# A change to a kernel

A Trainium2 kernel in raw Bass. Each change is traced through the code before it is run; then its result is given, and at the end why.

## The kernel

This version passes the check below. Parts that the changes do not touch are left out, as marked.

~~~python
from contextlib import ExitStack
import concourse.bass as bass
from concourse import mybir
F32 = mybir.dt.float32
F32R = mybir.dt.float32r
I32 = mybir.dt.int32
ALU = mybir.AluOpType
ACT = mybir.ActivationFunctionType
AX_X = mybir.AxisListType.X
P = 128
BANK = 512
NEG_INF = -1e30
def cond_resid_kernel(nc, x, fside, shared_gate, prompt_type, Wg, Wu, Wd, Sg, Su, Sd, W1, b1, v, out):
    B, S, D = x.shape
    E, _, F = Wg.shape
    A = W1.shape[1]
    KD = D // P
    NT = S // BANK
    NJ = S // P
    NEXP = E + 1
    TILES = 4
    STEPS = NEXP * F // (P * TILES)
    HALVES = F // (P * TILES)
    UNITS = TILES * NT
    UB = STEPS * UNITS
# ... lines 26 to 34 stand in the diff
    with ExitStack() as ctx:
        def sb(name, shape, dt=F32):
            return ctx.enter_context(nc.sbuf_tensor(name, shape, dt))
        def bank(name):
            return ctx.enter_context(nc.psum_tensor(name, [P, BANK], F32))
        def sem(name):
            return ctx.enter_context(nc.semaphore(name))
        x_nat = sb("x_nat", [P, B, NJ, D])
        xT = sb("xT", [P, B, KD, S])
        xT_hi = sb("xT_hi", [P, B, KD, S], F32R)
        xT_lo = sb("xT_lo", [P, B, KD, S], F32R)
        raw_gu = sb("raw_gu", [P, NSLOT, 2 * KD, SW])
        raw_d = sb("raw_d", [P, NSLOT, SLOT, D])
        wgu_hi = sb("wgu_hi", [P, TILES, 2 * KD, P], F32R)
        wgu_lo = sb("wgu_lo", [P, TILES, 2 * KD, P], F32R)
        wd_hi = sb("wd_hi", [P, TILES, D], F32R)
        wd_lo = sb("wd_lo", [P, TILES, D], F32R)
        gate_silu = sb("gate_silu", [P, 2, BANK])
        h = sb("h", [P, 2, BANK])
        h_hi = sb("h_hi", [P, HS, BANK], F32R)
        h_lo = sb("h_lo", [P, HS, BANK], F32R)
# ... lines 56 to 63 left out
        w_before = sb("w_before", [P, B])
        w_after = sb("w_after", [P, B])
        w_self = sb("w_self", [P, B])
        f_before = sb("f_before", [P, B])
        f_after = sb("f_after", [P, B])
        f_self = sb("f_self", [P, B])
        W1_sb = sb("W1_sb", [P, KD, A])
        b1_sb = sb("b1_sb", [A, 1])
        v_sb = sb("v_sb", [A, 1])
        v_rep = sb("v_rep", [A, P])
        ones = sb("ones", [P, P])
        zero = sb("zero", [P, 1])
        ident = sb("ident", [P, P])
        before = sb("before", [P, P])
        after = sb("after", [P, P])
# ... lines 79 to 82 left out
        blk_mask = sb("blk_mask", [NJ, B, S])
        cnt_rest = sb("cnt_rest", [P, B])
        cnt_slope = sb("cnt_slope", [P, B])
        cnt = sb("cnt", [P, B, NJ])
        attnT = sb("attnT", [A, B, S])
        score = sb("score", [P, B, S])
        score_self = sb("score_self", [P, B, S])
        max_before = sb("max_before", [P, B, S])
        qmax = sb("qmax", [P, B, S])
        score_col = sb("score_col", [P, B, NJ])
        blk_max = sb("blk_max", [P, B, NJ])
        blk_max_diag = sb("blk_max_diag", [NJ, B, NJ])
        blk_max_col = sb("blk_max_col", [NJ, B])
        e_blk = sb("e_blk", [P, B, NJ])
        e_diag = sb("e_diag", [P, B, NJ, NJ])
        carry = sb("carry", [NJ, B, S])
        blk_before, blk_after = (qmax[0:NJ, i, :].rearrange("i (j p) -> i j p", p=P) for i in range(2))
        probT = score_self[:].rearrange("p b (j q) -> p b j q", q=P)
        x1 = sb("x1", [P, B, NJ, XA])
        blk_sum = sb("blk_sum", [NJ, B, D + 1])
# ... lines 103 to 110 stand in the diff
        ones_ready = sem("ones_ready")
        ident_ready = sem("ident_ready")
        const_step = sem("const_step")
        gate_step = sem("gate_step")
        xT_done = sem("xT_done")
        xT_copied = sem("xT_copied")
        x_hi_done = sem("x_hi_done")
        x_split0 = sem("x_split0")
        x_hi1_done = sem("x_hi1_done")
        x_split1 = sem("x_split1")
        staged = [sem(f"staged{s}") for s in range(NSLOT)]
        gu_hi_done = sem("gu_hi_done")
        gu_split = sem("gu_split")
        d_hi_done = sem("d_hi_done")
        d_split = sem("d_split")
        gate_done = sem("gate_done")
        up_done = sem("up_done")
        silu_done = sem("silu_done")
        h_done = sem("h_done")
        h_hi_done = sem("h_hi_done")
        h_split = sem("h_split")
        down_done = sem("down_done")
        x1T_done = sem("x1T_done")
        attn_done = sem("attn_done")
        tanh_done = sem("tanh_done")
        x1_done = sem("x1_done")
# ... lines 137 to 143 stand in the diff
        e_done = sem("e_done")
        carry_arg = sem("carry_arg")
        carry_done = sem("carry_done")
# ... lines 147 to 171 stand in the diff
            def load_x(b, t):
                n = NJ // NT
                sp.dma_start(x_nat[:, b, t * n:(t + 1) * n, :], x_dram[b, t]).then_inc(x_loaded[b][t], 16)
            def load_slot(s, g, u, d, f0):
                for n, w in enumerate((g, u)):
                    sp.dma_start(raw_gu[:, s, n * KD:(n + 1) * KD, :],
                                 w[:, f0:f0 + SW].rearrange("(k p) f -> p k f", p=P)).then_inc(staged[s], 16)
                sp.dma_start(raw_d[:, s, :, :],
                             d[f0:f0 + SW, :].rearrange("(j p) d -> p j d", p=P)).then_inc(staged[s], 16)
            def load_expert(g, u, d, slot0, fresh=False):
# ... lines 182 to 195 left out
            with sp.Fori(1, E) as e:
                load_expert(Wg[e], Wu[e], Wd[e], e * per)
            load_expert(Sg, Su, Sd, E * per)
            with sp.Fori(0, E) as e:
                load_expert(Wg[e], Wu[e], Wd[e], e * per + NEXP * per)
            load_expert(Sg, Su, Sd, (NEXP + E) * per)
            for b in range(B):
                for t in range(NT):
                    n = NJ // NT
                    sp.wait_ge(out_done, b * NJ + (t + 1) * n)
                    sp.dma_start(out_dram[b, t], x_nat[:, b, t * n:(t + 1) * n, :]).then_inc(stored, 16)
            sp.wait_ge(stored, 16 * B * NT)
        @block.gpsimd
        def _(pool):
            steps = [0]
            def const(ins):
                steps[0] += 1
                ins.then_inc(const_step, 1)
                pool.wait_ge(const_step, steps[0])
            nc.gpsimd.memset(zero[:], 0.0).then_inc(ones_ready, 1)
            nc.gpsimd.memset(ones[:], 1.0).then_inc(ones_ready, 1)
            pool.wait_ge(ones_ready, 2)
            nc.gpsimd.affine_select(out=ident[:], in_=ones[:], compare_op=ALU.is_equal, fill=0.0, base=0,
                                    pattern=[[1, P]], channel_multiplier=-1).then_inc(ident_ready, 1)
            def split_tile(f, step, first=False):
                s, j = f // SLOT, f % SLOT
                n = step * TILES + f
                if j == 0:
                    pool.wait_ge(staged[s], (step + 1) * 3 * 16)
                gu = raw_gu[:, s, :, j * P:(j + 1) * P]
                if not first:
                    pool.wait_ge(up_done, (n - TILES + 1) * NT)
                nc.gpsimd.tensor_tensor(wgu_hi[:, f, :, :], gu,
                                        zero[:, 0:1].unsqueeze(2).broadcast_to([P, 2 * KD, P]), ALU.add).then_inc(gu_hi_done, 1)
                pool.wait_ge(gu_hi_done, n + 1)
                nc.gpsimd.tensor_tensor(wgu_lo[:, f, :, :], gu, wgu_hi[:, f, :, :].bitcast(F32),
                                        ALU.subtract).then_inc(gu_split, 1)
                if not first:
                    pool.wait_ge(down_done, (n - TILES + 1) * NT)
                nc.gpsimd.tensor_tensor(wd_hi[:, f, :], raw_d[:, s, j, :], zero[:, 0:1].broadcast_to([P, D]),
                                        ALU.add).then_inc(d_hi_done, 1)
                pool.wait_ge(d_hi_done, n + 1)
                nc.gpsimd.tensor_tensor(wd_lo[:, f, :], raw_d[:, s, j, :], wd_hi[:, f, :].bitcast(F32),
                                        ALU.subtract).then_inc(d_split, 1)
            for f in range(TILES):
                split_tile(f, 0, first=True)
            pool.wait_ge(xT_copied, 2 * KD * NT)
            for k in range(KD):
                for t in range(NT):
                    half = slice(t * BANK, (t + 1) * BANK)
                    nc.gpsimd.tensor_copy(xT_hi[:, 1, k, half], xT[:, 1, k, half]).then_inc(x_hi1_done, 1)
# ... lines 247 to 259 stand in the diff
                                              pattern=[[sign, NJ], [0, P]], channel_multiplier=-sign))
            const(nc.gpsimd.affine_select(out=eye[:], in_=ones[:, 0:NJ * NJ].rearrange("p (i j) -> p i j", j=NJ),
                                          compare_op=ALU.is_equal, fill=0.0, base=0,
                                          pattern=[[1, NJ], [-1, NJ]], channel_multiplier=0))
# ... lines 264 to 269 stand in the diff
            const(nc.gpsimd.tensor_scalar(is_pre[:], ptype[:], 0.0, None, ALU.is_equal))
            const(nc.gpsimd.tensor_scalar(is_post[:], ptype[:], 1.0, None, ALU.is_equal))
            const(nc.gpsimd.tensor_scalar(w_before[:], is_post[:], -1.0, 1.0, ALU.mult, ALU.add))
            const(nc.gpsimd.tensor_scalar(w_after[:], is_pre[:], -1.0, 1.0, ALU.mult, ALU.add))
            const(nc.gpsimd.tensor_tensor(w_self[:], is_pre[:], is_post[:], ALU.add))
            for flag, w in ((f_before, w_before), (f_after, w_after), (f_self, w_self)):
                const(nc.gpsimd.tensor_scalar(flag[:], w[:], 1.0, -NEG_INF, ALU.subtract, ALU.mult))
            const(nc.gpsimd.tensor_tensor(cnt_slope[:], w_before[:], w_after[:], ALU.subtract))
# ... lines 278 to 283 stand in the diff
                const(nc.gpsimd.tensor_scalar(mask[:, b, :], ident[:], w_self[:, one], None, ALU.mult))
# ... lines 285 to 304 stand in the diff
                                        ALU.subtract).then_inc(carry_arg, 1)
        @block.scalar
        def _(act):
            act.dma_start(probs[:], fside.unsqueeze(0).broadcast_to([P, B, E])).then_inc(gates_loaded, 16)
            act.dma_start(sg[:], shared_gate.unsqueeze(0).broadcast_to([P, B])).then_inc(gates_loaded, 16)
            act.dma_start(ptype_i[:], prompt_type.unsqueeze(0).broadcast_to([P, B])).then_inc(l1_loaded, 16)
            act.dma_start(W1_sb[:], W1.rearrange("(k p) a -> p k a", p=P)).then_inc(l1_loaded, 16)
            act.dma_start(b1_sb[:], b1.unsqueeze(1)).then_inc(l1_loaded, 16)
            act.dma_start(v_sb[:], v.unsqueeze(1)).then_inc(l1_loaded, 16)
            for b in range(B):
                for t in range(NT):
                    for k in range(KD):
# ... lines 317 to 371 stand in the diff
            nc.vector.tensor_scalar(sg_rest[:], sg[:], -1.0, 1.0, ALU.mult, ALU.add).then_inc(gate_step, 1)
            dve.wait_ge(gate_step, 1)
            for b in range(B):
                for n in range(HALVES):
                    nc.vector.tensor_scalar(gates[:, b, 0:E, n], probs[:, b, :], sg_rest[:, b:b + 1], None,
                                            ALU.mult).then_inc(gate_step, 1)
                    nc.vector.tensor_copy(gates[:, b, E:NEXP, n], sg[:, b:b + 1]).then_inc(gate_step, 1)
            gate_of = gates[:].rearrange("p b e n -> p (b e n)")
            for t in range(NT):
                for k in range(KD):
                    n = t * KD + k + 1
                    half = slice(t * BANK, (t + 1) * BANK)
                    dve.wait_ge(xT_copied, n)
                    nc.vector.tensor_copy(xT_hi[:, 0, k, half], xT[:, 0, k, half]).then_inc(x_hi_done, 1)
                    dve.wait_ge(x_hi_done, n)
# ... lines 387 to 475 stand in the diff
                n = NJ // NT
                for t in range(NT):
                    pe.wait_ge(x_loaded[b][t], 16)
                    for k in range(KD):
                        if b:
                            pe.wait_ge(xT_copied, ((b - 1) * NT + t) * KD + k + 1)
                        for j in range(n):
                            last = nc.tensor.transpose(acc[k][t][:, j * P:(j + 1) * P],
                                                       x_nat[:, b, t * n + j, k * P:(k + 1) * P], ident[:])
                        last.then_inc(xT_done, 1)
            def three_pass(ps, w_hi, w_lo, a_hi, a_lo, start, stop):
# ... lines 487 to 504 stand in the diff
                    pe.wait_ge(d_split, step * TILES + (f + 1))
# ... lines 506 to 623 stand in the diff
    import numpy as np
    import concourse.bacc as bacc
    from concourse.bass_utils import run_bass_kernel_spmd
    nc = bacc.Bacc("TRN2", target_bir_lowering=False, num_devices=1)
    arrays, args = {}, []
    for name in _INS:
        a = np.ascontiguousarray(inputs[name])
        arrays[f"in_{name}"] = a
        args.append(nc.dram_tensor(f"in_{name}", a.shape, mybir.dt.from_np(a.dtype), kind="ExternalInput").ap())
    args.append(nc.dram_tensor("out_x", inputs["x"].shape, F32, kind="ExternalOutput").ap())
    cond_resid_kernel(nc, *args)
    return run_bass_kernel_spmd(nc, [arrays], core_ids=[0]).results[0]["out_x"]
~~~

## The check

Each version is built for the chip and then run in the instruction-level simulator with its race detector on. The run must end, and the outputs must be finite and agree with the reference within bounds. A version can fail by a data race, a semaphore race, a deadlock, NaN or inf, wrong values, a read of memory that it has not written, or a refusal by the build. The simulator fills memory that was never written with NaN and refuses most reads of bytes that still belong to an earlier tile.

## Change 1, to the kernel above

~~~diff
--- before.py
+++ after.py
@@ -26,9 +26,11 @@
     SLOT = 2
     NSLOT = TILES // SLOT
     SW = SLOT * P
-    HS = 4
     LAG = 2
+    HS = LAG
+    LAST = UNITS + UNITS // 2
     JB = BANK // D
+    NB = NJ // JB
     XA = D + 4
     x_dram = x.rearrange("b (h j p) d -> b h p j d", p=P, j=NJ // NT)
     out_dram = out.rearrange("b (h j p) d -> b h p j d", p=P, j=NJ // NT)
@@ -103,8 +105,9 @@
         den = sb("den", [P, B, NJ])
         rden = sb("rden", [P, B, NJ])
         acc = [[bank(f"acc{d}{t}") for t in range(NT)] for d in range(KD)]
-        gate_ps = [bank(f"gate{i}") for i in range(2)]
-        up_ps = [bank(f"up{i}") for i in range(2)]
+        gate_ps = bank("gate_ps")
+        up_ps = bank("up_ps")
+        spare = [bank(f"spare{i}") for i in range(2)]
         x_loaded = [[sem(f"x_loaded{b}{t}") for t in range(NT)] for b in range(B)]
         gates_loaded = sem("gates_loaded")
         l1_loaded = sem("l1_loaded")
@@ -137,7 +140,7 @@
         x1_copied = sem("x1_copied")
         score_done = sem("score_done")
         score_copied = sem("score_copied")
-        self_done = sem("self_done")
+        self_copied = sem("self_copied")
         col_done = sem("col_done")
         col_copied = sem("col_copied")
         dve_l1 = sem("dve_l1")
@@ -147,25 +150,28 @@
         prob_done = sem("prob_done")
         sum_done = sem("sum_done")
         sum_copied = sem("sum_copied")
-        den_done = sem("den_done")
         pool_done = sem("pool_done")
         out_done = sem("out_done")
         stored = sem("stored")
+        MAXIMA = ("before0", "after0", "before", "after", "max1", "qmax", "parg")
+        BLOCKS = ("blkmax", "diag", "blkcol", "earg")
         DVE_L1 = {}
-        for b in range(B):
-            for s in ("before0", "before", "after0", "after", "max1", "qmax", "parg", "blkmax", "diag", "blkcol", "earg"):
-                DVE_L1[s, b] = len(DVE_L1) + 1
-        for b in range(B):
-            for s in ("ediag", "den", "rden"):
-                DVE_L1[s, b] = len(DVE_L1) + 1
+        def dve_steps(b, *names):
+            for name in names:
+                DVE_L1[name, b] = len(DVE_L1) + 1
+        HEAD = NB
+        dve_steps(0, *MAXIMA, *BLOCKS, "ediag")
+        dve_steps(0, *(f"{x}{j}" for j in range(HEAD) for x in ("den", "rden")))
+        dve_steps(1, *BLOCKS, *MAXIMA[:4], "ediag", *MAXIMA[4:])
+        dve_steps(0, *(f"{x}{j}" for j in range(HEAD, NJ) for x in ("den", "rden")))
+        dve_steps(1, *(f"{x}{j}" for j in range(NJ) for x in ("den", "rden")))
         CONST_STEPS = 2 + 4 + 1 + 2 + 1 + 1 + 6 + 3 + 3 + B * (2 + 4 + 3 + 2)
-        ATTN = [gate_ps[0], up_ps[0]]
-        X1 = [gate_ps[1], up_ps[1]]
-        SCORE = [[acc[b][t] for t in range(NT)] for b in range(B)]
-        COL = [ATTN[b][:, 0:NJ] for b in range(B)]
-        DEN = [ATTN[b][:, NJ:2 * NJ] for b in range(B)]
-        SUM = [X1[b][0:NJ, 0:D + 1] for b in range(B)]
-        POOLED = [acc[d][t] for d in range(KD) for t in range(NT)]
+        ATTN = spare
+        X1 = [spare[1], spare[0]]
+        SCORE = [spare, [gate_ps, up_ps]]
+        COL = spare[0][:, 0:NJ]
+        SUM = [ps[0:NJ, 0:D + 1] for ps in (gate_ps, up_ps)]
+        POOLED = [acc[d][t] for t in range(NT) for d in range(KD)]
         block = ctx.enter_context(nc.Block())
         @block.sync
         def _(sp):
@@ -247,13 +253,14 @@
                     pool.wait_ge(x_hi1_done, k * NT + t + 1)
                     nc.gpsimd.tensor_tensor(xT_lo[:, 1, k, half], xT[:, 1, k, half],
                                             xT_hi[:, 1, k, half].bitcast(F32), ALU.subtract).then_inc(x_split1, 1)
-            with pool.Fori(1, 2) as step:
-                for f in range(TILES):
-                    split_tile(f, step)
+            def split_steps(first, end):
+                with pool.Fori(first, end) as step:
+                    for f in range(TILES):
+                        split_tile(f, step)
+            split_steps(1, 2)
             for m, sign in ((before, 1), (after, -1)):
-                nc.gpsimd.affine_select(out=m[:], in_=ones[:], compare_op=ALU.is_gt, fill=0.0, base=0,
-                                        pattern=[[sign, P]], channel_multiplier=-sign).then_inc(const_step, 1)
-                steps[0] += 1
+                const(nc.gpsimd.affine_select(out=m[:], in_=ones[:], compare_op=ALU.is_gt, fill=0.0, base=0,
+                                              pattern=[[sign, P]], channel_multiplier=-sign))
             for m, sign in ((blk_before, 1), (blk_after, -1)):
                 const(nc.gpsimd.memset(m, 1.0))
                 const(nc.gpsimd.affine_select(out=m, in_=m, compare_op=ALU.is_gt, fill=0.0, base=0,
@@ -264,6 +271,7 @@
             const(nc.gpsimd.iota(pos_i[:], pattern=[[P, NJ]], base=0, channel_multiplier=1))
             const(nc.gpsimd.tensor_copy(pos[:], pos_i[:]))
             const(nc.gpsimd.memset(x1[:, :, :, D:XA], 1.0))
+            split_steps(2, 3)
             pool.wait_ge(l1_loaded, 4 * 16)
             const(nc.gpsimd.tensor_scalar(v_rep[:], ones[0:A, :], v_sb[:, 0:1], None, ALU.mult))
             const(nc.gpsimd.tensor_copy(ptype[:], ptype_i[:]))
@@ -278,6 +286,7 @@
             const(nc.gpsimd.tensor_scalar(cnt_rest[:], w_after[:], float(S - 1), None, ALU.mult))
             const(nc.gpsimd.tensor_tensor(cnt_rest[:], cnt_rest[:], w_self[:], ALU.add))
             for b in range(B):
+                split_steps(3 + b, 4 + b)
                 one = slice(b, b + 1)
                 const(nc.gpsimd.tensor_scalar(cnt[:, b, :], pos[:], cnt_slope[:, one], cnt_rest[:, one],
                                               ALU.mult, ALU.add))
@@ -285,20 +294,15 @@
                 for m, w in ((before, w_before), (after, w_after)):
                     const(nc.gpsimd.tensor_scalar(probT[:, b, 0, :], m[:], w[:, one], None, ALU.mult))
                     const(nc.gpsimd.tensor_tensor(mask[:, b, :], mask[:, b, :], probT[:, b, 0, :], ALU.add))
-                const(nc.gpsimd.tensor_scalar(blk_mask[:, b], blk_before.rearrange("i j p -> i (j p)"), w_before[0:NJ, one], None, ALU.mult))
+                const(nc.gpsimd.tensor_scalar(blk_mask[:, b], blk_before.rearrange("i j p -> i (j p)"),
+                                              w_before[0:NJ, one], None, ALU.mult))
                 const(nc.gpsimd.tensor_scalar(carry[:, b], blk_after.rearrange("i j p -> i (j p)"),
                                               w_after[0:NJ, one], None, ALU.mult))
                 const(nc.gpsimd.tensor_tensor(blk_mask[:, b], blk_mask[:, b], carry[:, b], ALU.add))
                 for m in (mask[:, b], blk_mask[:, b]):
                     const(nc.gpsimd.tensor_scalar(m, m, 1.0, -NEG_INF, ALU.subtract, ALU.mult))
             assert steps[0] == CONST_STEPS
-            with pool.Fori(2, B * STEPS) as step:
-                for f in range(TILES):
-                    split_tile(f, step)
-            for b in range(B):
-                pool.wait_ge(score_copied, NT * (b + 1))
-                nc.gpsimd.tensor_scalar(score_self[:, b, :], score[:, b, :], f_self[:, b:b + 1], None,
-                                        ALU.add).then_inc(self_done, 1)
+            split_steps(3 + B, B * STEPS)
             for b in range(B):
                 pool.wait_ge(dve_l1, DVE_L1["qmax", b])
                 nc.gpsimd.tensor_tensor(carry[:, b], blk_mask[:, b], qmax[0:NJ, b, :],
@@ -317,55 +321,78 @@
                         act.wait_ge(xT_done, (b * NT + t) * KD + k + 1)
                         nc.scalar.activation(xT[:, b, k, t * BANK:(t + 1) * BANK], acc[k][t][:],
                                              ACT.Copy).then_inc(xT_copied, 1)
-            with act.Fori(0, B * STEPS) as step:
-                for u in range(UNITS):
-                    act.wait_ge(gate_done, step * UNITS + (u + 1))
-                    nc.scalar.activation(gate_silu[:, u % 2, :], gate_ps[u % 2][:], ACT.Silu).then_inc(silu_done, 1)
+            def silu(u, step):
+                act.wait_ge(gate_done, step * UNITS + (u + 1))
+                nc.scalar.activation(gate_silu[:, u % 2, :], gate_ps[:], ACT.Silu).then_inc(silu_done, 1)
             def tanh(b):
                 for t in range(NT):
                     act.wait_ge(attn_done, b * NT + t + 1)
                     nc.scalar.activation(attnT[:, b, t * BANK:(t + 1) * BANK], ATTN[t][0:A, :], ACT.Tanh,
                                          bias=b1_sb[:, 0:1]).then_inc(tanh_done, 1)
-            def copy_x1(b):
-                for n in range(NJ // JB):
-                    act.wait_ge(x1_done, b * (NJ // JB) + n + 1)
+            def copy_score(b):
+                for t in range(NT):
+                    half = slice(t * BANK, (t + 1) * BANK)
+                    act.wait_ge(score_done, b * NT + t + 1)
+                    nc.scalar.activation(score[:, b, half], SCORE[b][t][:], ACT.Copy).then_inc(score_copied, 1)
+                for t in range(NT):
+                    half = slice(t * BANK, (t + 1) * BANK)
+                    nc.scalar.activation(score_self[:, b, half], SCORE[b][t][:], ACT.Identity,
+                                         bias=f_self[:, b:b + 1]).then_inc(self_copied, 1)
+            def copy_col(b):
+                act.wait_ge(col_done, b + 1)
+                nc.scalar.activation(score_col[:, b, :], COL, ACT.Copy).then_inc(col_copied, 1)
+            def copy_x1(b, *banks):
+                for n in banks:
+                    act.wait_ge(x1_done, b * NB + n + 1)
                     nc.scalar.activation(x1[:, b, n * JB:(n + 1) * JB, 0:D],
                                          X1[n % 2][:].rearrange("p (j d) -> p j d", d=D),
                                          ACT.Copy).then_inc(x1_copied, 1)
-            def copy_score(b):
-                for t in range(NT):
-                    act.wait_ge(score_done, b * NT + t + 1)
-                    nc.scalar.activation(score[:, b, t * BANK:(t + 1) * BANK], SCORE[b][t][:],
-                                         ACT.Copy).then_inc(score_copied, 1)
-            def copy_col(b):
-                act.wait_ge(col_done, b + 1)
-                nc.scalar.activation(score_col[:, b, :], COL[b], ACT.Copy).then_inc(col_copied, 1)
-            def exps(b):
+            def exp_blocks(b):
                 act.wait_ge(dve_l1, DVE_L1["earg", b])
                 nc.scalar.activation(e_blk[:, b, :], e_blk[:, b, :], ACT.Exp).then_inc(e_done, 1)
+            def copy_sum(b):
+                act.wait_ge(sum_done, b + 1)
+                nc.scalar.activation(blk_sum[:, b, :], SUM[b], ACT.Copy).then_inc(sum_copied, 1)
+            def exp_carry(b):
                 act.wait_ge(carry_arg, b + 1)
+                act.wait_ge(dve_l1, DVE_L1["blkcol", b])
                 nc.scalar.activation(carry[:, b, :], carry[:, b, :], ACT.Exp,
                                      bias=blk_max_col[:, b:b + 1]).then_inc(carry_done, 1)
+            def exp_probs(b):
                 act.wait_ge(dve_l1, DVE_L1["parg", b])
                 act.wait_ge(col_copied, b + 1)
                 for j in range(NJ):
                     nc.scalar.activation(probT[:, b, j, :], probT[:, b, j, :], ACT.Exp,
                                          bias=score_col[:, b, j:j + 1]).then_inc(prob_done, 1)
-            def copy_sum(b):
-                act.wait_ge(sum_done, b + 1)
-                nc.scalar.activation(blk_sum[:, b, :], SUM[b], ACT.Copy).then_inc(sum_copied, 1)
-            tanh(0)
-            copy_x1(0)
+            with act.Fori(0, B * STEPS - 2) as step:
+                for u in range(UNITS):
+                    silu(u, step)
+            for n in range(2 * UNITS):
+                silu(n % UNITS, B * STEPS - 2 + n // UNITS)
+                k = n - (2 * UNITS - LAST)
+                if k == 0:
+                    tanh(0)
+                elif k == 1:
+                    copy_score(0)
+                elif k == 2:
+                    copy_col(0)
+                elif k == 3:
+                    copy_x1(0, 0, 1)
+                elif k == 4:
+                    copy_x1(0, 2, 3)
+            exp_blocks(0)
+            exp_carry(0)
+            exp_probs(0)
+            copy_sum(0)
             tanh(1)
-            copy_score(0)
-            copy_x1(1)
             copy_score(1)
-            copy_col(0)
+            copy_x1(1, 0, 1)
             copy_col(1)
-            exps(0)
-            copy_sum(0)
-            exps(1)
+            copy_x1(1, 2, 3)
+            exp_blocks(1)
             copy_sum(1)
+            exp_carry(1)
+            exp_probs(1)
         @block.vector
         def _(dve):
             dve.wait_ge(gates_loaded, 2 * 16)
@@ -387,89 +414,131 @@
                     nc.vector.tensor_tensor(xT_lo[:, 0, k, half], xT[:, 0, k, half],
                                             xT_hi[:, 0, k, half].bitcast(F32), ALU.subtract).then_inc(x_split0, 1)
             dve.wait_ge(gate_step, 1 + 2 * B * HALVES)
-            for b in range(B):
-                with dve.Fori(b * STEPS, (b + 1) * STEPS) as step:
-                    for u in range(UNITS):
-                        n = step * UNITS + (u + 1)
-                        i, s = u % 2, u % HS
-                        dve.wait_ge(silu_done, n)
-                        dve.wait_ge(up_done, n)
-                        nc.vector.scalar_tensor_tensor(out=h[:, i, :], in0=gate_silu[:, i, :],
-                                                       scalar=gate_of[:, bass.ds(step, 1)], in1=up_ps[i][:],
-                                                       op0=ALU.mult, op1=ALU.mult).then_inc(h_done, 1)
-                        dve.wait_ge(h_done, n)
-                        nc.vector.tensor_copy(h_hi[:, s, :], h[:, i, :]).then_inc(h_hi_done, 1)
-                        dve.wait_ge(h_hi_done, n)
-                        nc.vector.tensor_tensor(h_lo[:, s, :], h[:, i, :], h_hi[:, s, :].bitcast(F32),
-                                                ALU.subtract).then_inc(h_split, 1)
+            def hidden(u, step):
+                n = step * UNITS + (u + 1)
+                i, s = u % 2, u % HS
+                dve.wait_ge(silu_done, n)
+                dve.wait_ge(up_done, n)
+                nc.vector.scalar_tensor_tensor(out=h[:, i, :], in0=gate_silu[:, i, :],
+                                               scalar=gate_of[:, bass.ds(step, 1)], in1=up_ps[:],
+                                               op0=ALU.mult, op1=ALU.mult).then_inc(h_done, 1)
+                dve.wait_ge(h_done, n)
+                nc.vector.tensor_copy(h_hi[:, s, :], h[:, i, :]).then_inc(h_hi_done, 1)
+                dve.wait_ge(h_hi_done, n)
+                nc.vector.tensor_tensor(h_lo[:, s, :], h[:, i, :], h_hi[:, s, :].bitcast(F32),
+                                        ALU.subtract).then_inc(h_split, 1)
+            def residual(b):
                 dve.wait_ge(down_done, (b + 1) * UB)
                 for t in range(NT):
                     for k in range(KD):
                         half = slice(t * BANK, (t + 1) * BANK)
                         nc.vector.tensor_tensor(xT[:, b, k, half], acc[k][t][:], xT[:, b, k, half],
                                                 ALU.add).then_inc(x1T_done, 1)
+            counted = [0]
             def step_done(name, b, ins):
+                counted[0] += 1
+                assert DVE_L1[name, b] == counted[0]
                 ins.then_inc(dve_l1, 1)
-                return DVE_L1[name, b]
             def after_step(name, b):
                 dve.wait_ge(dve_l1, DVE_L1[name, b])
-            def maxima(b):
-                one = slice(b, b + 1)
+            def max_ends(b):
+                step_done("before0", b, nc.vector.memset(max_before[:, b, 0:1], NEG_INF))
+                step_done("after0", b, nc.vector.memset(qmax[:, b, S - 1:S], NEG_INF))
+            def max_scan_before(b):
                 sc = score[:, b, :]
-                step_done("before0", b, nc.vector.memset(max_before[:, b, 0:1], NEG_INF))
                 dve.wait_ge(score_copied, NT * (b + 1))
                 step_done("before", b, nc.vector.tensor_tensor_scan(
                     max_before[:, b, 1:S], sc[:, 0:S - 1], sc[:, 0:S - 1], NEG_INF, ALU.max, ALU.max))
-                step_done("after0", b, nc.vector.memset(qmax[:, b, S - 1:S], NEG_INF))
+            def max_scan_after(b):
+                sc = score[:, b, :]
                 step_done("after", b, nc.vector.tensor_tensor_scan(
                     qmax[:, b, S - 2::-1], sc[:, S - 1:0:-1], sc[:, S - 1:0:-1], NEG_INF, ALU.max, ALU.max))
+            def max_join_before(b):
                 after_step("before", b)
-                dve.wait_ge(self_done, b + 1)
-                dve.wait_ge(const_step, CONST_STEPS)
+                dve.wait_ge(self_copied, NT * (b + 1))
                 step_done("max1", b, nc.vector.scalar_tensor_tensor(
-                    out=score_self[:, b, :], in0=max_before[:, b, :], scalar=f_before[:, one],
+                    out=score_self[:, b, :], in0=max_before[:, b, :], scalar=f_before[:, b:b + 1],
                     in1=score_self[:, b, :], op0=ALU.add, op1=ALU.max))
+            def max_join_after(b):
                 after_step("max1", b)
                 step_done("qmax", b, nc.vector.scalar_tensor_tensor(
-                    out=qmax[:, b, :], in0=qmax[:, b, :], scalar=f_after[:, one],
+                    out=qmax[:, b, :], in0=qmax[:, b, :], scalar=f_after[:, b:b + 1],
                     in1=score_self[:, b, :], op0=ALU.add, op1=ALU.max))
+            def prob_args(b):
                 after_step("qmax", b)
                 step_done("parg", b, nc.vector.tensor_tensor(
                     probT[:, b], mask[:, b, :].unsqueeze(1).broadcast_to([P, NJ, P]),
                     qmax[:, b, :].rearrange("p (j q) -> p j q", q=P), ALU.subtract))
+            def block_maxima(b):
+                dve.wait_ge(score_copied, NT * (b + 1))
                 step_done("blkmax", b, nc.vector.tensor_reduce(
-                    blk_max[:, b, :], sc.rearrange("p (j l) -> p j l", l=P), AX_X, ALU.max))
+                    blk_max[:, b, :], score[:, b, :].rearrange("p (j l) -> p j l", l=P), AX_X, ALU.max))
                 after_step("blkmax", b)
                 step_done("diag", b, nc.vector.tensor_tensor(
                     blk_max_diag[:, b, :], blk_max[0:NJ, b, :], ident[0:NJ, 0:NJ], ALU.mult))
                 after_step("diag", b)
                 step_done("blkcol", b, nc.vector.tensor_reduce(
-                    blk_max_col[:, one], blk_max_diag[:, b, :], AX_X, ALU.add))
+                    blk_max_col[:, b:b + 1], blk_max_diag[:, b, :], AX_X, ALU.add))
                 dve.wait_ge(col_copied, b + 1)
                 step_done("earg", b, nc.vector.tensor_tensor(
                     e_blk[:, b, :], score_col[:, b, :], blk_max[:, b, :], ALU.subtract))
-            def weights(b):
+            def block_weights(b):
                 dve.wait_ge(e_done, b + 1)
                 step_done("ediag", b, nc.vector.tensor_tensor(
                     e_diag[:, b], e_blk[:, b, :].unsqueeze(2).broadcast_to([P, NJ, NJ]), eye[:], ALU.mult))
-            def finish(b):
-                dve.wait_ge(den_done, b + 1)
-                step_done("den", b, nc.vector.tensor_tensor(den[:, b, :], DEN[b], cnt[:, b, :], ALU.mult))
-                after_step("den", b)
-                step_done("rden", b, nc.vector.reciprocal(rden[:, b, :], den[:, b, :]))
-                after_step("rden", b)
-                for j in range(NJ):
-                    dve.wait_ge(pool_done, b * NJ // JB + j // JB + 1)
-                    nc.vector.scalar_tensor_tensor(
-                        out=x_nat[:, b, j, :], in0=POOLED[j // JB][:, j % JB * D:(j % JB + 1) * D],
-                        scalar=rden[:, b, j:j + 1], in1=x1[:, b, j, 0:D], op0=ALU.mult,
-                        op1=ALU.add).then_inc(out_done, 1)
-            maxima(0)
-            maxima(1)
-            weights(0)
-            finish(0)
-            weights(1)
-            finish(1)
+            def finish(b, blocks):
+                for j in blocks:
+                    ps = POOLED[j % len(POOLED)]
+                    dve.wait_ge(pool_done, b * NJ + j + 1)
+                    step_done(f"den{j}", b, nc.vector.tensor_tensor(den[:, b, j:j + 1], ps[:, D:D + 1],
+                                                                    cnt[:, b, j:j + 1], ALU.mult))
+                    after_step(f"den{j}", b)
+                    step_done(f"rden{j}", b, nc.vector.reciprocal(rden[:, b, j:j + 1], den[:, b, j:j + 1]))
+                    after_step(f"rden{j}", b)
+                    nc.vector.scalar_tensor_tensor(out=x_nat[:, b, j, :], in0=ps[:, 0:D],
+                                                   scalar=rden[:, b, j:j + 1], in1=x1[:, b, j, 0:D],
+                                                   op0=ALU.mult, op1=ALU.add).then_inc(out_done, 1)
+            with dve.Fori(0, STEPS) as step:
+                for u in range(UNITS):
+                    hidden(u, step)
+            hidden(0, STEPS)
+            residual(0)
+            for u in range(1, UNITS):
+                hidden(u, STEPS)
+            with dve.Fori(STEPS + 1, B * STEPS - 2) as step:
+                for u in range(UNITS):
+                    hidden(u, step)
+            dve.wait_ge(const_step, CONST_STEPS)
+            for n in range(2 * UNITS):
+                hidden(n % UNITS, B * STEPS - 2 + n // UNITS)
+                k = n - (2 * UNITS - LAST)
+                if k == 1:
+                    max_ends(0)
+                elif k == 2:
+                    max_scan_before(0)
+                elif k == 3:
+                    max_scan_after(0)
+                elif k == 4:
+                    max_join_before(0)
+                elif k == 5:
+                    max_join_after(0)
+                elif k == 6:
+                    prob_args(0)
+                elif k == 7:
+                    block_maxima(0)
+            block_weights(0)
+            residual(1)
+            finish(0, range(HEAD))
+            block_maxima(1)
+            max_ends(1)
+            max_scan_before(1)
+            max_scan_after(1)
+            block_weights(1)
+            max_join_before(1)
+            max_join_after(1)
+            prob_args(1)
+            finish(0, range(HEAD, NJ))
+            finish(1, range(NJ))
         @block.tensor
         def _(pe):
             def transpose_x(b):
@@ -487,18 +556,25 @@
                 nc.tensor.matmul(ps, w_hi, a_hi, start=start, stop=False)
                 nc.tensor.matmul(ps, w_hi, a_lo, start=False, stop=False)
                 return nc.tensor.matmul(ps, w_lo, a_hi, start=False, stop=stop)
-            def gate_up(b, u, step):
+            def project(ps, w0, b, u, first=False):
                 f, t = u // NT, u % NT
                 half = slice(t * BANK, (t + 1) * BANK)
-                if t == 0:
-                    pe.wait_ge(gu_split, step * TILES + (f + 1))
-                if not (isinstance(step, int) and step * UNITS + u < 2):
-                    pe.wait_ge(h_done, step * UNITS + (u - 1))
-                for ps, w0, done in ((gate_ps[u % 2], 0, gate_done), (up_ps[u % 2], KD, up_done)):
-                    for k in range(KD):
-                        last = three_pass(ps[:], wgu_hi[:, f, w0 + k, :], wgu_lo[:, f, w0 + k, :],
-                                          xT_hi[:, b, k, half], xT_lo[:, b, k, half], k == 0, k == KD - 1)
-                    last.then_inc(done, 1)
+                for k in range(KD):
+                    if first:
+                        pe.wait_ge(x_split0, k + 1)
+                    mm = three_pass(ps[:], wgu_hi[:, f, w0 + k, :], wgu_lo[:, f, w0 + k, :],
+                                    xT_hi[:, b, k, half], xT_lo[:, b, k, half], k == 0, k == KD - 1)
+                return mm
+            def gate(b, u, step, first=False):
+                if u % NT == 0:
+                    pe.wait_ge(gu_split, step * TILES + (u // NT + 1))
+                if not first:
+                    pe.wait_ge(silu_done, step * UNITS + u)
+                project(gate_ps, 0, b, u, first).then_inc(gate_done, 1)
+            def up(b, u, step, first=False):
+                if not first:
+                    pe.wait_ge(h_done, step * UNITS + u)
+                project(up_ps, KD, b, u).then_inc(up_done, 1)
             def down(u, step, start=False, stop=False):
                 f, t = u // NT, u % NT
                 if t == 0:
@@ -506,118 +582,125 @@
                 pe.wait_ge(h_split, step * UNITS + (u + 1))
                 for d in range(KD):
                     cols = slice(d * P, (d + 1) * P)
-                    last = three_pass(acc[d][t][:], wd_hi[:, f, cols], wd_lo[:, f, cols],
-                                      h_hi[:, u % HS, :], h_lo[:, u % HS, :], start, stop)
-                last.then_inc(down_done, 1)
-            pe.wait_ge(ident_ready, 1)
-            transpose_x(0)
-            for b in range(B):
-                s0 = b * STEPS
-                if b == 0:
-                    pe.wait_ge(x_split0, KD)
-                    gate_up(0, 0, 0)
-                    transpose_x(1)
-                    pe.wait_ge(x_split0, KD * NT)
-                    gate_up(0, 1, 0)
-                    pe.wait_ge(xT_copied, B * KD * NT)
-                gate_up(b, 2, s0)
-                if b:
-                    pe.wait_ge(x1T_done, b * KD * NT)
-                down(0, s0, start=True)
-                gate_up(b, 3, s0)
-                down(1, s0, start=True)
-                with pe.Fori(s0, s0 + STEPS - 1) as step:
-                    for u in range(LAG + 2, UNITS):
-                        gate_up(b, u, step)
-                        down(u - LAG, step)
-                    for u in range(LAG):
-                        gate_up(b, u, step + 1)
-                        down(UNITS - LAG + u, step)
-                    for u in range(LAG, LAG + 2):
-                        gate_up(b, u, step + 1)
-                        down(u - LAG, step + 1)
-                last = s0 + STEPS - 1
-                for u in range(LAG + 2, UNITS):
-                    gate_up(b, u, last)
-                    down(u - LAG, last)
-                if b + 1 < B:
-                    pe.wait_ge(x_split1, KD * NT)
-                    for u in range(LAG):
-                        gate_up(b + 1, u, last + 1)
-                        down(UNITS - LAG + u, last, stop=True)
+                    mm = three_pass(acc[d][t][:], wd_hi[:, f, cols], wd_lo[:, f, cols],
+                                    h_hi[:, u % HS, :], h_lo[:, u % HS, :], start, stop)
+                mm.then_inc(down_done, 1)
+            def unit(b, u, step):
+                gate(b, u, step)
+                down((u - LAG) % UNITS, step if u >= LAG else step - 1)
+                up(b, u, step)
             def attn(b):
                 for t in range(NT):
-                    if b:
-                        pe.wait_ge(tanh_done, (b - 1) * NT + t + 1)
                     for k in range(KD):
                         mm = nc.tensor.matmul(ATTN[t][0:A, :], W1_sb[:, k, :],
                                               xT[:, b, k, t * BANK:(t + 1) * BANK], start=k == 0, stop=k == KD - 1)
                     mm.then_inc(attn_done, 1)
-            def transpose_x1(b):
-                for n in range(NJ // JB):
-                    g = b * (NJ // JB) + n
-                    if g >= 2:
-                        pe.wait_ge(x1_copied, g - 1)
+            def score_row(b):
+                for t in range(NT):
+                    pe.wait_ge(tanh_done, b * NT + t + 1)
+                    nc.tensor.matmul(SCORE[b][t][:], v_rep[:], attnT[:, b, t * BANK:(t + 1) * BANK],
+                                     start=True, stop=True).then_inc(score_done, 1)
+            def score_cols(b):
+                for j in range(NJ):
+                    mm = nc.tensor.matmul(COL[:, j:j + 1], attnT[:, b, j * P:(j + 1) * P], v_sb[:, 0:1],
+                                          start=True, stop=True)
+                mm.then_inc(col_done, 1)
+            def transpose_x1(b, *banks):
+                for n in banks:
+                    if n >= 2:
+                        pe.wait_ge(x1_copied, b * NB + n - 1)
                     for j in range(JB):
                         for k in range(KD):
                             tok = (n * JB + j) * P
                             mm = nc.tensor.transpose(X1[n % 2][:, j * D + k * P:j * D + (k + 1) * P],
                                                      xT[:, b, k, tok:tok + P], ident[:])
                     mm.then_inc(x1_done, 1)
-            def score_row(b):
-                for t in range(NT):
-                    pe.wait_ge(tanh_done, b * NT + t + 1)
-                    nc.tensor.matmul(SCORE[b][t][:], v_rep[:], attnT[:, b, t * BANK:(t + 1) * BANK],
-                                     start=True, stop=True).then_inc(score_done, 1)
-            def score_cols(b):
-                for j in range(NJ):
-                    mm = nc.tensor.matmul(COL[b][:, j:j + 1], attnT[:, b, j * P:(j + 1) * P], v_sb[:, 0:1],
-                                          start=True, stop=True)
-                mm.then_inc(col_done, 1)
             def block_sums(b):
                 pe.wait_ge(dve_l1, DVE_L1["ediag", b])
-                pe.wait_ge(x1_copied, (NJ // JB) * (b + 1))
+                pe.wait_ge(x1_copied, NB * (b + 1))
                 for j in range(NJ):
                     mm = nc.tensor.matmul(SUM[b], e_diag[:, b, j, :], x1[:, b, j, 0:D + 1],
                                           start=j == 0, stop=j == NJ - 1)
                 mm.then_inc(sum_done, 1)
-            def pooled(b):
-                pe.wait_ge(prob_done, NJ * (b + 1))
+            def pooled(b, blocks):
                 pe.wait_ge(sum_copied, b + 1)
                 pe.wait_ge(carry_done, b + 1)
-                for j in range(NJ):
-                    nc.tensor.matmul(DEN[b][:, j:j + 1], probT[:, b, j, :], x1[:, b, j, D:D + 1],
-                                     start=True, stop=False)
-                    mm = nc.tensor.matmul(DEN[b][:, j:j + 1], carry[:, b, j * P:(j + 1) * P], blk_sum[:, b, D:D + 1],
-                                          start=False, stop=True)
-                mm.then_inc(den_done, 1)
-                for j in range(NJ):
-                    if b and j % JB == 0:
-                        pe.wait_ge(out_done, (b - 1) * NJ + j + JB)
-                    ps = POOLED[j // JB][:, j % JB * D:(j % JB + 1) * D]
-                    nc.tensor.matmul(ps, probT[:, b, j, :], x1[:, b, j, 0:D], start=True, stop=False)
-                    mm = nc.tensor.matmul(ps, carry[:, b, j * P:(j + 1) * P], blk_sum[:, b, 0:D],
-                                          start=False, stop=True)
-                    if j % JB == JB - 1:
-                        mm.then_inc(pool_done, 1)
+                for j in blocks:
+                    n = b * NJ + j
+                    if n >= len(POOLED):
+                        pe.wait_ge(out_done, n - len(POOLED) + 1)
+                    pe.wait_ge(prob_done, n + 1)
+                    ps = POOLED[j % len(POOLED)][:, 0:D + 1]
+                    nc.tensor.matmul(ps, probT[:, b, j, :], x1[:, b, j, 0:D + 1], start=True, stop=False)
+                    nc.tensor.matmul(ps, carry[:, b, j * P:(j + 1) * P], blk_sum[:, b, :],
+                                     start=False, stop=True).then_inc(pool_done, 1)
+            pe.wait_ge(ident_ready, 1)
+            transpose_x(0)
+            gate(0, 0, 0, first=True)
+            up(0, 0, 0, first=True)
+            transpose_x(1)
+            pe.wait_ge(x_split0, KD * NT)
+            gate(0, 1, 0)
+            up(0, 1, 0)
+            for b in range(B):
+                s0 = b * STEPS
+                for u in range(LAG, 2 * LAG):
+                    gate(b, u, s0)
+                    if b == 0:
+                        pe.wait_ge(xT_copied, B * KD * NT)
+                    else:
+                        pe.wait_ge(x1T_done, KD * (u - LAG + 1))
+                    down(u - LAG, s0, start=True)
+                    up(b, u, s0)
+                steps = STEPS - 1 if b + 1 < B else STEPS - 2
+                with pe.Fori(s0, s0 + steps) as step:
+                    for u in range(2 * LAG, UNITS):
+                        unit(b, u, step)
+                    for u in range(2 * LAG):
+                        unit(b, u, step + 1)
+                if b + 1 < B:
+                    last = s0 + STEPS - 1
+                    for u in range(2 * LAG, UNITS):
+                        unit(b, u, last)
+                    pe.wait_ge(x_split1, KD * NT)
+                    for u in range(LAG):
+                        gate(b + 1, u, last + 1)
+                        down(UNITS - LAG + u, last, stop=True)
+                        up(b + 1, u, last + 1)
             pe.wait_ge(const_step, CONST_STEPS)
-            pe.wait_ge(h_done, B * UB - 1)
-            attn(0)
-            for u in range(UNITS - LAG, UNITS):
-                down(u, B * STEPS - 1, stop=True)
-            transpose_x1(0)
+            for k in range(LAST):
+                n = B * UB - LAST + k
+                unit(1, n % UNITS, n // UNITS)
+                if k == 0:
+                    attn(0)
+                elif k == 1:
+                    score_row(0)
+                elif k == 2:
+                    pe.wait_ge(score_copied, NT)
+                    pe.wait_ge(self_copied, NT)
+                    score_cols(0)
+                elif k == 3:
+                    pe.wait_ge(col_copied, 1)
+                    transpose_x1(0, 0, 1)
+                elif k == 4:
+                    transpose_x1(0, 2, 3)
+            down(UNITS - 2, B * STEPS - 1, stop=True)
+            block_sums(0)
+            down(UNITS - 1, B * STEPS - 1, stop=True)
             pe.wait_ge(x1T_done, B * KD * NT)
             attn(1)
-            score_row(0)
-            transpose_x1(1)
+            pooled(0, range(2))
             score_row(1)
-            score_cols(0)
+            transpose_x1(1, 0)
             score_cols(1)
-            pe.wait_ge(score_copied, B * NT)
-            block_sums(0)
-            pooled(0)
+            pooled(0, range(2, HEAD))
+            pe.wait_ge(col_copied, 2)
+            transpose_x1(1, 1, 2, 3)
+            pooled(0, range(HEAD, NJ - 2))
+            pe.wait_ge(self_copied, B * NT)
             block_sums(1)
-            pooled(1)
+            pooled(0, range(NJ - 2, NJ))
+            pooled(1, range(NJ))
 _INS = ["x", "fside_Bx8_0", "condB_sharedgateprob", "itok_B_0_2", "L0_cond_Wg", "L0_cond_Wu", "L0_cond_Wd",
         "L0_cond_Sg", "L0_cond_Su", "L0_cond_Sd", "L1_cond_W1", "L1_cond_b1", "L1_cond_v"]
 def kernel(**inputs):
~~~

### Trace

1. The diff in order.
   - Constants: HS 4→LAG=2; LAST=UNITS+UNITS//2; NB=NJ//JB.
   - PSUM: one gate_ps, one up_ps, two spare banks.
   - Semaphores: self_done→self_copied; den_done removed; DVE_L1 renumbered.
   - Aliases: ATTN and SCORE[0] on spare; X1=[spare[1], spare[0]]; COL on spare[0]; SCORE[1] and SUM on gate_ps/up_ps; POOLED on acc.
   - GpSimd: weight splits interleaved with the constants; the score_self pass is removed.
   - ScalarE: silu on one bank; layer-1 copies split and reordered, the first batch's among the last silus.
   - VectorE: hidden, residual and the layer-1 steps reordered; the denominator is read per block from the pooled bank.
   - TensorE: gate / down / up per unit; layer 1 reordered.

2. Sizes. The literal banks 0..3 in `transpose_x1` give NB=4, and the two literal rows of batches give B=2. With KD=2, D=256, JB=2, NJ=8, NT=2, UNITS=8, LAST=12. PSUM: 4 acc + gate + up + 2 spare = 8 banks, which fits exactly.

3. Does one gate bank race? `pe.wait_ge(silu_done, step * UNITS + u)` holds gate(n) until silu(n-1) has read gate_ps. `pe.wait_ge(h_done, step * UNITS + u)` does the same for up_ps. gate_silu has two slots: silu(n) needs gate(n), which follows up(n-1) on TensorE, and up(n-1) waited for h_done ≥ n-1, so hidden(n-2) has read its slot. The Trainium skill states that matmuls start and complete in program order. Closed.

4. Does HS=2 overwrite h_hi too early? hidden(n) waits up_done ≥ n+1. In `unit` the order is gate(n), down(n-2), up(n), so the last reader of slot n%2 has completed. The first units, the batch boundary and the u=2,3 openings keep that order. This closes by in-order TensorE completion.

5. The batch boundary. TensorE issues gate(1,0), down(6), up(1,0), gate(1,1), down(7), up(1,1). up(1,1) needs hidden(0, STEPS), which VectorE runs before residual(0). residual(0) waits down_done ≥ UB, met by down(7). For u=2 TensorE waits x1T_done ≥ 2, for u=3 ≥ 4; residual is t-major, so these free acc[*][0], then acc[*][1]. No cycle.

6. Unit counts. For b=1 the loop ends at unit 3 of step 2·STEPS-2, leaving 16-4 = 12 = LAST units. ScalarE sets k=n-4 over its 16 units, so k=0 falls on the same unit 4 on both engines. VectorE uses the same offset. Consistent.

7. DVE_L1 against call order. Batch 0: before0, after0, before, after, max1, qmax, parg, blkmax, diag, blkcol, earg, ediag, then den/rden 0..3. Batch 1: blkmax..earg, before0, after0, before, after, ediag, max1, qmax, parg. Then den/rden 4..7 of batch 0, then batch 1. The calls follow this order, so the assert holds. CONST_STEPS is unchanged: the two affine_selects already counted one each.

8. Constants against new readers. TensorE waits const_step before attn(0); score_done therefore orders ScalarE's read of f_self and its write of score_self after GpSimd's use of probT. VectorE waits CONST_STEPS before touching qmax, which held blk_before/blk_after. Closed.

9. Spare banks, batch 0. attn(0) → tanh_done 1,2 → score_row(0) → score_copied 2 and self_copied 2 → score_cols(0) → col_copied 1 → transposes of banks 0,1 → x1_copied 1,2 → banks 2,3. ScalarE runs tanh, copy_score, copy_col, copy_x1(0,0,1), copy_x1(0,2,3): the same order. x1_done and x1_copied end at 4. Closed.

10. The batch 0 tail. block_sums(0) waits for ediag, whose VectorE predecessor hidden(last) waited for the last silu, so gate_ps is free. block_weights(0) precedes residual(1), so TensorE reaches down(7) without a cycle. ScalarE runs exp_blocks, exp_carry, exp_probs, copy_sum for batch 0; each input comes from VectorE, GpSimd or block_sums(0). sum_copied=1 and carry_done=1 admit `pooled(0, range(2))`.

11. Spare banks, batch 1: do the two queues still agree? TensorE issues, in order:
   - `attn(1)`, `pooled(0, range(2))`, `score_row(1)`;
   - `transpose_x1(1, 0)`: x1_done 4→5, in spare[1], free since tanh_done 4;
   - `score_cols(1)`: spare[0], col_done=2;
   - `pooled(0, range(2, HEAD))`;
   - `pe.wait_ge(col_copied, 2)`, then `transpose_x1(1, 1, 2, 3)`: x1_done 6, 7, 8.

   ScalarE issues `tanh(1)`, `copy_score(1)`, `copy_x1(1, 0, 1)`, `copy_col(1)`, `copy_x1(1, 2, 3)`.

12. ScalarE with numbers. copy_x1(1, 0, 1), n=0: `act.wait_ge(x1_done, b * NB + n + 1)` waits for 4+0+1=5, met by transpose_x1(1, 0). n=1: it waits for 6. The only increment to 6 is `mm.then_inc(x1_done, 1)` for bank 1 inside `transpose_x1(1, 1, 2, 3)`. That stands behind TensorE's wait for col_copied ≥ 2.

13. Can col_copied reach 2 by another path? Its only printed increment is in copy_col; copy_col(0) gave 1, and copy_col(1) sits after copy_x1(1, 0, 1) on ScalarE. The skill states that the ScalarE queue is strict FIFO, and its stream blocks on the unmet wait. So ScalarE waits for x1_done 6 from TensorE, while TensorE waits for col_copied 2 from ScalarE. x1_done stays at 5, col_copied at 1.

14. Can another engine break the cycle? VectorE, after finish(0, range(4)), enters block_maxima(1) and stops at `dve.wait_ge(col_copied, b + 1)` = 2. GpSimd waits for qmax of batch 1, which lies behind that. SP waits for out_done 8 after storing the first half of batch 0. None increments x1_done or col_copied.

15. Remaining places. The per-block denominator reads one PSUM input (`ps[:, D:D + 1]`) with an SBUF cnt, which is legal. POOLED reuse waits out_done ≥ n-3, and VectorE reads den from that bank earlier in its own order. These raise no separate fault, though the later blocks are never reached.

16. Weighing: no race or refusal was found before the batch 1 tail. The crossed waits of steps 11–13 depend on no timing: every schedule reaches TensorE at col_copied ≥ 2 and ScalarE at x1_done ≥ 6. The forecast is a hang, with the remaining batch 0 rows and all of batch 1 not stored.

Verdict before the run: it deadlocks (chance of passing: 2 in 100).

### Result

The version deadlocked.

~~~text
DeadlockException: Deadlock detected!
simulate(): machine quiescent with 42 timeline(s) still parked — deadlock:
  core 0 I-1225: parked on SemWait { wait: SyncWait { sync_type: semaphore, id: 138, ant_name: Some("col_copied"), wait_mode: sem_ge_imm, wait_value: Some(2), wait_reg: None }, receive_overhead_ns: 7 }
  core 0 I-2417: parked on SemWait { wait: SyncWait { sync_type: semaphore, id: 138, ant_name: Some("col_copied"), wait_mode: sem_ge_imm, wait_value: Some(2), wait_reg: None }, receive_overhead_ns: 29 }
  core 0 I-241: parked on SemWait { wait: SyncWait { sync_type: semaphore, id: 147, ant_name: Some("out_done"), wait_mode: sem_ge_imm, wait_value: Some(8), wait_reg: None }, receive_overhead_ns: 0 }
[cut]
~~~

## Trying a fix

Steps 12 to 14 found it: the cut message parks I-1225 and I-2417 on `col_copied` 2, I-241 on `out_done` 8. ScalarE can copy columns between banks 0 and 1. Splitting its copies keeps TensorE's guard on `spare[0]`; moving bank 1's transpose earlier would overwrite the columns.

~~~diff
--- before.py
+++ after.py
@@ -387,7 +387,7 @@
             tanh(1)
             copy_score(1)
-            copy_x1(1, 0, 1)
+            copy_x1(1, 0)
             copy_col(1)
-            copy_x1(1, 2, 3)
+            copy_x1(1, 1, 2, 3)
             exp_blocks(1)
             copy_sum(1)
~~~

ScalarE now waits for `x1_done` 5, `col_done` 2, then `x1_done` 6, 7 and 8, the order in which TensorE issues that work. Banks 2 and 3 still wait for `x1_copied` 5 and 6, and the totals stay at 8. The risk is a race or wrong value in the batch 1 tail, hidden until now; recounting its waits and bank reuse finds none, though left-out lines remain unseen. Chance of passing: 90 in 100.

The patched version passed the check.

The run confirms that the patched order ends without a deadlock, a reported race or wrong values; it was not run on a chip. The patch cures the fault and gives up no printed overlap. The try says that an earlier bank 1 transpose "would overwrite the columns". That holds between `score_cols(1)` and the wait; placed before `score_cols(1)`, the transpose would be overwritten instead, unless `x1_copied` guarded it.

## Why change 1 failed

The deciding rule comes from the code: each engine's block runs in order, and an unmet wait blocks all that follows. The printed part of the message shows the waits for `col_copied` 2; that ScalarE stands at `x1_done` 6 is read from the code, and the pass after moving only that copy bears it out. Before the change, `COL` and `X1` lay in separate banks and TensorE did not wait for `col_copied` before its transposes, so ScalarE could copy all of `x1` first. The Trainium skill's page on debugging hangs names unsatisfiable semaphore waits as a cause, so a chip would hang too (not run).

The trace in hindsight. The forecast was right. Steps 11 to 14 decided it and hold.

Step 10 leaves out one input: the bias `score_col` of `exp_probs(0)` comes from ScalarE's own earlier `copy_col(0)`, which adds no wait on another engine. The pass of the patched version supports, for the check, the bank reuse in steps 3 to 10 and the per-block denominator in step 15, since it keeps those lines. Step 2 inferred NB=4 and B=2 from literal arguments, because the shapes are not printed; the message's wait values fit them.

To carry over. When copies and transposes that hand banks to each other are regrouped on two in-order queues, write both queues' waits and increments side by side with their counts, and check that no grouped call waits for an increment behind its own later signal.
